# A change to a kernel

A Trainium2 kernel in raw Bass. Each change is traced through the code before it is run; then its result is given, and at the end why.

## The inputs

The reference program's inputs, by name, type and shape:

~~~text
L0_attn_x: float32 [8, 512, 128]
L0_attn_w_qkv: float32 [128, 384]
L0_attn_w_out: float32 [128, 128]
L0_ffn_router_w: float32 [7, 128]
L0_ffn_w_gate: float32 [7, 128, 512]
L0_ffn_w_up: float32 [7, 128, 512]
L0_ffn_w_down: float32 [7, 512, 128]
L0_ffn_sw_gate: float32 [1, 128, 512]
L0_ffn_sw_up: float32 [1, 128, 512]
L0_ffn_sw_down: float32 [1, 512, 128]
L1_attn_W_qkv: float32 [384, 128]
L1_attn_W_out: float32 [128, 128]
L1_ffn_gate_W: float32 [128, 8]
L1_ffn_gate_b: float32 [8]
L1_ffn_W1: float32 [8, 128, 256]
L1_ffn_b1: float32 [8, 256]
L1_ffn_W2: float32 [8, 256, 128]
L1_ffn_b2: float32 [8, 128]
L1_ffn_ln_gamma: float32 [128]
L1_ffn_ln_beta: float32 [128]
~~~

## The kernel

This version passes the check below. Parts that the changes do not touch are left out, as marked.

~~~python
import struct
from contextlib import ExitStack
import concourse.bass as bass
from concourse import mybir
F32 = mybir.dt.float32
BF16 = mybir.dt.bfloat16
U32 = mybir.dt.uint32
I32 = mybir.dt.int32
ALU = mybir.AluOpType
ACT = mybir.ActivationFunctionType
AX = mybir.AxisListType
P = 128
D = 128
S = 512
B = 8
NT = S // P
# ... lines 17 to 30 left out
EPS = 1e-5
# ... lines 32 to 138 left out
def attention(nc, X, const, w, scratch, causal, due=None, gate=None, routed=None):
# ... lines 140 to 142 left out
    U = 8 if causal else 10
    R = 2 if causal else NT + 1
    SMU = len(TILES) if causal else HG * NT
# ... lines 146 to 154 left out
    with nc.cleanup_on_exit(), ExitStack() as ctx:
        def sb(name, shape, dt=F32):
            return ctx.enter_context(nc.sbuf_tensor(L + name, shape, dt))
# ... lines 158 to 161 left out
        E = routed.E if causal else sb("e", [P, NE, 2 * S])
# ... lines 163 to 195 left out
        MT = MTF[:, 0:NT * MROWS].rearrange("p (t m) -> p t m", t=NT)
# ... lines 197 to 200 left out
        BOTH = sb("both", [P, 2, S])
        ON = BOTH[:, 0, :].rearrange("p (t d) -> p t d", t=NT)
        OT = BOTH[:, 1, :]
        NONES = 2 * NG if causal else 1
        ST = ctx.enter_context(nc.psum_tensor(L + "st", [P, 2, 2 * S], F32))
        SM = ctx.enter_context(nc.psum_tensor(L + "sm", [P, 2, S], F32))
        OA = ctx.enter_context(nc.psum_tensor(L + "oa", [P, S], F32))
        MI = ctx.enter_context(nc.psum_tensor(L + "mi", [P, S], F32))
        s_ones = sem("ones")
# ... lines 210 to 220 left out
        s_xt = sem("xt")
# ... lines 222 to 227 left out
        s_mx = sem("mx")
# ... lines 229 to 232 left out
        s_st = sem("st")
        s_ex = sem("ex")
        s_tri = sem("tri")
        s_pv = sem("pv")
        s_ev = sem("ev")
# ... lines 238 to 252 left out
        if causal:
# ... lines 254 to 260 left out
            s_tx, s_rx, s_up, s_sg, s_h, s_y, s_ys = (sem(n) for n in ("stx", "srx", "sup", "ssg", "sh", "sy", "sys"))
# ... lines 262 to 272 left out
        if gate:
# ... lines 274 to 281 left out
            s_gw = sem("gw")
# ... lines 283 to 293 left out
            s_r = sem("gr")
            s_gex = sem("gex")
            s_gpo = sem("gpo")
            s_gc = sem("gc")
# ... lines 298 to 300 left out
            s_sc = [sem(f"gsc{i}") for i in range(RING1)]
            s_pad = sem("gpad")
            marks = {}
# ... lines 304 to 310 left out
        if gate:
            experts = Experts(nc, const, gate, sb, sem, s_r, s_gw, marks, ST, SM, OA, MI, QS, KS, E)
        SLOTS = B * NG
        def loaded(b):
            return 16 * (2 * SPLIT * (b + 1) + (0 if causal else b))
# ... lines 316 to 322 left out
        def gating():
# ... lines 324 to 326 left out
            for q, (lo, hi) in enumerate(GROUPS):
# ... lines 328 to 330 left out
                for name, position, *part in plan:
                    yield NG * U * hi + position, (name, q, *part)
                for k, position in enumerate(at):
# ... lines 334 to 339 stand in the diff
            for name, ahead, *args in STEPS_W[g]:
                which = ahead + (b if name in SEQ else n)
                event = (name, which, *args)
                if 0 <= which < (B if name in SEQ else SLOTS) and event not in PROLOGUE_W:
                    yield event
        def slot(n):
# ... lines 346 to 403 left out
            for i in range(U):
# ... lines 405 to 411 left out
                if n and i >= CUT and n + 2 < SLOTS:
                    top = [("smax", n + 2, sum(EARLY[:i - CUT]) + j) for j in range(EARLY[i - CUT])]
                lead = 1 if causal else 0
                ev += top[:lead] + [("scores", n, i)] + top[lead:] + at.get(i, [])
# ... lines 416 to 422 stand in the diff
        order.append(("ready", 0))
        for n in range(SLOTS):
# ... lines 425 to 436 stand in the diff
                return MI[:, :]
            if causal and not b:
                return SM[:, int(name == "rot"), :]
            if name == "xT":
                return MI[:, :]
# ... lines 442 to 459 left out
        def walk(eng, handlers):
            turn = -1
            for e in order:
                turn += e[0] in BANK
                if e[0] == "ready" and eng is nc.tensor:
                    if causal:
                        eng.wait_ge(s_rope, 8)
                    else:
                        eng.wait_ge(s_mark, NT)
                    eng.wait_ge(s_init, 2 * NV)
                    eng.wait_ge(s_ones, NONES)
                if e[0] not in handlers:
                    continue
                own = e[0] in ("proj", "rot", "values") and e[1] == 0
                if e[0] in BANK and eng is nc.tensor and turn and not own:
                    eng.wait_ge(*emptied(turn - 1))
                of = (e[1],) if e[0] in SEQ else (e[1], e[1] % NG, e[1] // NG)
                handlers[e[0]](*of, turn, *e[2:])
# ... lines 478 to 487 left out
        block = ctx.enter_context(nc.Block())
        @block.vector
        def _(dve):
# ... lines 491 to 661 left out
            def g_norm(b, turn):
                if b == 0:
                    for j in range(2):
                        dve.tensor_copy(gate.BASE[:, 1, j, :], const["base"]).then_inc(s_gbase, 1)
# ... lines 666 to 675 left out
            def g_shift(b, turn):
# ... lines 677 to 680 left out
            def g_logits(b, turn):
# ... lines 682 to 687 left out
            def g_soft(q, turn, part):
                lo, hi = GROUPS[q]
                T = NT * (hi - lo)
# ... lines 691 to 697 left out
                def first(j):
# ... lines 699 to 720 left out
            def g_place(q, turn):
                lo, hi = GROUPS[q]
                T = NT * (hi - lo)
                dve.wait_ge(s_full, turns.index(("g_count", q)) + 1)
                base = gate.BASE[:, (q - 1) % 2]
                AT, EQ = gate.AT[:, :, 0:T, :], gate.EQ[:, :, 0:T, :]
                if q:
                    for b in range(*GROUPS[q - 1]):
                        dve.wait_ge(s_sc[b % RING1], 16 * NT * (b // RING1 + 1))
                st(dve.tensor_tensor, AT, counted(T)[:, :, 0:T, :],
                   base.rearrange("p j (a e) -> p j a e", a=1).broadcast_to([P, 2, T, TOP]), ALU.add)
                st.wait()
                dve.tensor_tensor(gate.BASE[:, q % 2], counted(T)[:, :, T, :], base, ALU.add).then_inc(s_gc, 1)
# ... lines 734 to 753 stand in the diff
                if not due and b == 0:
                    pe.wait_ge(s_c, 16)
                pe.wait_ge(s_ln, 2 * b + 2)
                for t in range(NT):
                    m = pe.transpose(bank(b, "xT", 0)[:, t * P:(t + 1) * P], xn[:, t, :], const["ident"])
                m.then_inc(s_full, 1)
            lent = {}
            def lend(b, side, second):
# ... lines 762 to 764 left out
                if b >= 2:
# ... lines 766 to 768 left out
                    pe.wait_ge(s_ex, U * n + 3 + second)
# ... lines 770 to 784 left out
            def turn_rows(i):
                pe.wait_ge(s_in[i % QUEUE0], 16 * (i // QUEUE0) + 16)
                if i:
                    pe.wait_ge(s_rx, i)
                pe.transpose(TX, XB[:, i % QUEUE0, 0:D], const["ident"]).then_inc(s_tx, 1)
            loaded_words = {}
            def routed_block(i, turn):
# ... lines 792 to 928 left out
            def sel(n, g, b, turn):
# ... lines 930 to 933 left out
            def heads_T(b, turn):
# ... lines 935 to 938 left out
            def out_proj(b, turn):
# ... lines 940 to 943 left out
            def g_turn(b, turn):
# ... lines 945 to 948 left out
            def g_logits(b, turn):
# ... lines 950 to 952 left out
                for t in range(NT):
                    m = pe.matmul(MI[:, t * TOP:(t + 1) * TOP], OT[:, t * P:(t + 1) * P], gate.GW[:, :], start=True,
                                  stop=True, skip_group_check=True)
                m.then_inc(s_full, 1)
            def g_count(q, turn):
# ... lines 958 to 971 stand in the diff
                if b:
                    act.wait_ge(s_vs, NV * b)
                lay(turn, bank(b, "xT", 0), xnT[:, :], s_xt)
            def norm_rows(b, turn):
                if causal and b >= 2:
                    act.wait_ge(s_shift, b - 1)
                    act.wait_ge(s_xt, b)
# ... lines 979 to 1006 left out
            def routed_block(i, turn):
# ... lines 1008 to 1041 left out
            def evac(n, g, b, turn):
# ... lines 1043 to 1064 left out
            def heads_T(b, turn):
# ... lines 1066 to 1068 left out
            def g_rows(b, turn):
                act.wait_ge(s_gsh, b + 1)
                room(act, b)
                for t in range(NT):
                    m = act.activation(ROWS[:, b % RING1 * NT + t, 0:D], X[:, b * NT + t, :], ACT.Identity,
                                       bias=gsh[:, b % 2, t:t + 1], scale=grs[:, b % 2, t:t + 1])
                m.then_inc(s_grow, 1)
                act.activation(ROWS[:, rows_of(b), IN_TOKEN].bitcast(U32), const["steps"][:, b * NT:(b + 1) * NT], ACT.Identity,
                               bias=const["row"]).then_inc(s_gtok, 1)
            def g_turn(b, turn):
                act.wait_ge(s_res, b + 1)
                lay(turn, MI[:, :], OT[:, :], s_gxt)
            def g_soft(q, turn, part):
                if part == 0:
                    T = NT * (GROUPS[q][1] - GROUPS[q][0])
                    act.wait_ge(s_r, marks["less", q])
                    act.activation(route.V[:, 0:T, :], route.V[:, 0:T, :], ACT.Exp).then_inc(s_gex, 1)
            def finish(b, turn):
                act.wait_ge(s_r, marks["padded"])
                for e in range(1, NE1, 2):
                    at = act.value_load(route.PAD[0:1, 0, e:e + 1], min_val=0, max_val=TOP * CAP - P)
                    act.dma_start(gate.rounds[0][bass.ds(at, P)], gate.ZE[:, 0:IN_ROW]).then_inc(s_pad, 16)
            def g_put(q, turn):
                act.wait_ge(s_r, marks["chosen", q])
                for k, b in enumerate(range(*GROUPS[q])):
# ... lines 1094 to 1106 stand in the diff
                if j and t == 0:
                    pool.wait_ge(s_yg[b % 4], 16 * 2 * NT * (b // 4) + (0 if b % 4 < 2 else 16 * NT))
                at = bass.IndirectOffsetOnAxis(ap=due[0][:, j, b * NT + t:b * NT + t + 1], axis=0)
                pool.indirect_dma_start(X[:, b * NT + t, :], None, due[1], at, compute_op=ALU.add
                                        ).then_inc(s_yg[b % 4], 16)
            def routed_block(i, turn):
# ... lines 1113 to 1151 left out
            def maxima(n, g, b, turn):
# ... lines 1153 to 1162 left out
                blocks = NM[:, 0:NT * HG, :].rearrange("p (w h) t -> p w (h t)", w=NT)
# ... lines 1164 to 1172 left out
                part = MT[:, :, :].rearrange("p t (s a h) -> p a s h t", s=SHIFTS, a=SPLIT)
# ... lines 1174 to 1223 left out
            def sel(n, g, b, turn):
# ... lines 1225 to 1242 left out
            def loads(part, turn):
# ... lines 1244 to 1250 left out
            def g_norm(b, turn):
# ... lines 1252 to 1258 left out
            def g_beta(b, turn):
# ... lines 1260 to 1264 left out
                pool.tensor_tensor(ROWS[:, rows_of(b), IN_XB:IN_XB + D], X[:, b * NT:(b + 1) * NT, :],
                                   across(gate.BE[:, :], [P, NT, D]), ALU.add).then_inc(s_gxb, 1)
            def g_put(q, turn):
                pool.wait_ge(s_r, marks["placed", q])
# ... lines 1269 to 1271 left out
            def scatter(b, turn, t):
# ... lines 1273 to 1276 left out
                    pool.wait_ge(s_gwt, b + 1)
                    pool.wait_ge(s_gnx, b + 1)
                k = (b - GROUPS[group_of(b)][0]) * NT + t
# ... lines 1280 to 1289 stand in the diff
                const["first"](sp, s_x, s_c, s_w)
                const["others"](sp)
            def parts_out(b, turn, side):
                if b:
                    sp.wait_ge(s_pt[side], NPT * (b + 1))
                if side == 0 and b >= 2:
                    for g in range(NG):
                        sp.wait_ge(s_rd[g], loaded(b - 2))
# ... lines 1298 to 1305 left out
            def stacks(b, turn, g):
# ... lines 1307 to 1320 left out
                for c in range(SPLIT):
                    part = scratch[b % 2, 1, c * DH:c * DH + rows_, heads, :]
                    sp.dma_start(KS[c * rows_:(c + 1) * rows_, heads, :], part).then_inc(s_rd[g], 16)
            def routed_block(i, turn):
# ... lines 1325 to 1328 left out
            def ones(b, turn, which, g=0):
# ... lines 1330 to 1342 left out
            def loads(part, turn):
# ... lines 1344 to 1347 left out
                if part == 1:
# ... lines 1349 to 1351 left out
                    sp.dma_start(gate.B2[0:1, :, :], gate.b2.rearrange("(a e) d -> a e d", a=1)).then_inc(s_gw, 16)
                    sp.dma_start(gate.GA[:, :], gate.gamma.partition_broadcast(P)).then_inc(s_gw, 16)
                    sp.wait_ge(s_gz, 3)
                    sp.dma_start(gate.rounds[0][SPARE * P:(SPARE + 1) * P], gate.ZE[:, 0:IN_ROW]).then_inc(s_gw, 16)
                    sp.dma_start(gate.rounds[1][SPARE * P:(SPARE + 1) * P], gate.ZE[:, :]).then_inc(s_gw, 16)
                if part == 2:
                    for side in range(2):
                        sp.wait_ge(s_pt[side], NPT * B)
                    sp.dma_start(gate.W2[:, :, :, :], gate.w2.rearrange("e (c h) d -> h e c d", h=P)).then_inc(s_gw, 16)
            def finish(b, turn):
                sp.wait_ge(s_r, marks["padded"])
                for e in range(0, NE1, 2):
                    at = sp.value_load(route.PAD[0:1, 0, e:e + 1], min_val=0, max_val=TOP * CAP - P)
                    sp.dma_start(gate.rounds[0][bass.ds(at, P)], gate.ZE[:, 0:IN_ROW]).then_inc(s_pad, 16)
                sp.wait_ge(s_gw, 16 * 7)
# ... lines 1367 to 1376 stand in the diff
    big = np.float32(1e30)
    freqs = (1.0 / np.float32(10000.0) ** (np.arange(0, DH, 2, dtype=np.float32) / DH)).astype(np.float32)
    angle = np.outer(freqs[(p % DH) // 2], np.arange(S, dtype=np.float32)).astype(np.float32)
    marks = np.zeros((P, NT), np.float32)
    for i in range(SPLIT):
        marks[MR0 + i:MR0 + NT * SPLIT:SPLIT] = np.eye(NT)
    parts = {
# ... lines 1384 to 1392 left out
        "base": np.tile((B * S + P) * np.arange(8, dtype=np.float32), (P, 1)),
# ... lines 1394 to 1396 left out
        "steps": np.tile(P * np.arange(B * NT, dtype=np.float32), (P, 1)),
        "upto": np.tile((np.arange(8)[None, :] <= np.arange(8)[:, None]).astype(np.float32).reshape(1, 64), (P, 1)),
        "block": np.tile(np.arange(72, dtype=np.float32), (P, 1)),
# ... lines 1400 to 1405 left out
    at, n = {}, 0
    for name, a in parts.items():
        at[name] = (n, n + a.shape[1])
        n += a.shape[1]
    return np.concatenate([a.astype(np.float32) for a in parts.values()], axis=1), at
def setup(nc, ctx, c_dram, at, x_dram, X, w0qkv, w0out, w1qkv, w1out, w1rot, s_late):
    def sb(name, shape, dt=F32):
        return ctx.enter_context(nc.sbuf_tensor(name, shape, dt))
    const = {}
    C = sb("const", [P, c_dram.shape[1]])
# ... lines 1416 to 1436 left out
    def first(sp, s_x, s_c, s_w):
# ... lines 1438 to 1448 left out
NE1 = 8
F1 = 256
HB1 = F1 // P
ROUNDS = 2
BOOST = 0.5
TOP = 8
# ... lines 1455 to 1461 left out
BLOCKS1 = 40
USED1 = 39
# ... lines 1464 to 1475 stand in the diff
FARBITS = 13
FAR = 1 << FARBITS
FW = F1 + HB1
LOADED = 8
IN_XB = D
IN_TOKEN, IN_W0, IN_W1, IN_NEXT = range(2 * D, 2 * D + 4)
# ... lines 1482 to 1484 left out
TT = B * NT
CAP = B * S + P
UN = 4
EBITS = 3
RBITS = 9
# ... lines 1490 to 1505 left out
def across(x, shape):
    return x.rearrange("p (a e) -> p a e", a=1).broadcast_to(shape)
class Routing:
    def __init__(self, nc, ctx, name, const, experts, together, blocks, tiles):
        def sb(n, shape, dt=F32):
            return ctx.enter_context(nc.sbuf_tensor(name + n, shape, dt))
        self.const, self.E, self.together, self.N, self.T = const, experts, together, blocks, tiles
# ... lines 1513 to 1518 left out
        self.HB = sb("HB", [P, self.sets, tiles, TOP], BF16)
# ... lines 1520 to 1522 left out
        self.PAD = sb("PAD", [P, self.sets, TOP], U32)
        self.CNT = sb("CNT", [P, TOP])
        self.GT = sb("GT", [P, TOP, TT])
        self.NB = sb("NB", [P, TOP])
        self.SQ = sb("SQ", [P, TOP, TOP])
        self.END = sb("END", [P, TOP])
        self.BEG = sb("BEG", [P, TOP])
        self.K = sb("K", [P, TOP])
        self.GE = sb("GE", [P, blocks, TOP])
        self.ON = sb("ON", [P, blocks, TOP])
        self.RJ = sb("RJ", [P, blocks, TOP])
        if together:
            self.EJ = sb("EJ", [P, blocks + 2 * UN])
            self.RB = sb("RB", [P, blocks])
            words = blocks // UN + 1
            self.WE = sb("WE", [P, words, UN + 2])
# ... lines 1539 to 1545 stand in the diff
        for j in range(2):
            best = self.BEST[:, j, lo:hi]
            st(dve.tensor_reduce, best, V, AX.X, ALU.max)
            st(dve.tensor_tensor, EQ, V, best.rearrange("p (t a) -> p t a", a=1).broadcast_to(wide), ALU.is_equal)
            st(dve.tensor_tensor, EQ, EQ, across(self.const["column_less"], wide), ALU.mult)
# ... lines 1551 to 1561 left out
    def count(self, pe, PO, sem, lo, hi):
        for i in range(self.sets):
            T = PO.shape[2] - 1
# ... lines 1565 to 1571 left out
    def place(self, st, dve, PO, lo, hi, bases):
        wide = [P, hi - lo, TOP]
        AT, EQ = self.AT[:, lo:hi, :], self.EQ[:, lo:hi, :]
        for j in range(2):
            if j < self.sets:
                st(dve.tensor_tensor, AT, PO[:, j, lo:hi, :], across(bases[j], wide), ALU.add)
# ... lines 1578 to 1598 stand in the diff
        st(dve.tensor_tensor, ON, ON, GE, ALU.subtract)
        yield
# ... lines 1601 to 1613 stand in the diff
        def sb(name, shape, dt=F32):
            return ctx.enter_context(nc.sbuf_tensor("a" + name, shape, dt))
        self.rows, self.results = rows, results
        self.E = sb("e", [P, 2 * HG, 2 * S])
# ... lines 1618 to 1620 left out
        self.TAB = sb("tab", [P, BLOCKS0 // UN + 1], I32)
# ... lines 1622 to 1624 left out
        at = QUEUE0 * OUT_ROW
# ... lines 1626 to 1629 left out
def route_and_share(nc, X, const, routed, SLOT, rows_dram, router, gate, up, down, sgate, sup, sdown):
# ... lines 1631 to 1634 left out
    with nc.cleanup_on_exit(), ExitStack() as ctx:
        def sb(name, shape, dt=F32):
            return ctx.enter_context(nc.sbuf_tensor("a" + name, shape, dt))
        def sem(name):
            return nc.alloc_semaphore(name="a" + name)
        def ps(name, shape):
            return ctx.enter_context(nc.psum_tensor("a" + name, shape, F32))
        route = Routing(nc, ctx, "a", const, NE0, True, BLOCKS0, TT)
        RT = sb("rt", [P, NE0])
        ROWS = sb("rows", [P, 2, TT, OUT_ROW])
        XT = sb("xT", [P, B * S])
# ... lines 1646 to 1652 left out
        BLOCK = sb("block", [P, 2, TT])
        TOKEN = sb("token", [P, 2, TT])
        HL = sb("hl", [P, RING, P])
        HB = sb("hb", [P, RING, BLOCKS0])
# ... lines 1657 to 1661 left out
        HT = sb("ht", [P, 3, S])
        G = ps("g", [P, 2, S])
        U = ps("u", [P, 2, S])
        Y = ps("y", [P, NT * D])
        TP = ps("tp", [P, S])
        RB = ps("rb", [P, S])
        INV = RB[:, TT * TOP:TT * TOP + BLOCKS0]
        RB = RB[:, 0:TT * TOP].rearrange("p (t e) -> p t e", e=TOP)
        PO = ps("po", [P, S])
        WORDS = PO[:, S - BLOCKS0:S]
        PO = PO[:, 0:(TT + 1) * TOP].rearrange("p (a t e) -> p a t e", a=1, e=TOP)
# ... lines 1673 to 1675 left out
        s_first = sem("first")
# ... lines 1677 to 1683 left out
        s_xt = sem("xt")
        s_rb = sem("rb")
        s_r = sem("r")
# ... lines 1687 to 1692 left out
        s_rows = sem("rows")
        s_gu = sem("gu")
        s_sg = sem("sg")
        s_h = sem("h")
        s_y = sem("y")
        s_c = sem("c")
        K, SH = HB0, NE0
        TH = TT // 2
        marks = {}
# ... lines 1702 to 1775 left out
        def walk(handlers):
            for event in events():
                if event[0] in handlers:
                    handlers[event[0]](*event[1:])
        block = ctx.enter_context(nc.Block())
# ... lines 1781 to 1786 left out
                    st(dve.tensor_scalar, TOKEN[:, j, :], const["steps"], const["row"], float(j * B * S), ALU.add,
                       ALU.add)
# ... lines 1789 to 1859 left out
                st(dve.tensor_tensor, route.ON[:, :, :], const["block"][:, 0:BLOCKS0].rearrange("p (j a) -> p j a", a=1)
                   .broadcast_to(shape), across(route.END[:, :], shape), ALU.is_equal)
# ... lines 1862 to 1878 left out
                    dve.tensor_scalar(HB[:, m % RING, :], const["block"][:, 0:BLOCKS0], BLOCK[:, j, t:t + 1], TOKEN[:, j, t:t + 1],
                                      ALU.is_equal, ALU.mult).then_inc(s_hb, 1)
# ... lines 1881 to 1997 left out
        def _(pool):
# ... lines 1999 to 2019 left out
class Gate:
    def __init__(self, nc, ctx, const, routed, rounds, goals, gate_w, gate_b, w1, b1, w2, b2, gamma, beta):
        def sb(name, shape, dt=F32):
            return ctx.enter_context(nc.sbuf_tensor("b" + name, shape, dt))
# ... lines 2024 to 2035 left out
        self.BASE = sb("base", [P, 2, 2, TOP])
        self.COUNT = sb("count", [P, 2, TOP])
        self.AT = sb("at", [P, 2, 2 * NT, TOP])
        self.EQ = sb("eq", [P, 2, 2 * NT, TOP])
        self.route = Routing(nc, ctx, "b", const, NE1, False, BLOCKS1, 2 * NT)
# ... lines 2041 to 2043 left out
        both = self.W2[:, :, :, :].rearrange("p e c d -> p (e c d)").rearrange("p (k s n) -> p k s n", k=2, s=2)
# ... lines 2045 to 2048 left out
class Experts:
    def __init__(self, nc, const, gate, sb, sem, s_r, s_gw, marks, ST, SM, OA, MI, QS, KS, E):
        self.nc, self.const, self.gate, self.goals, self.marks = nc, const, gate, gate.goals, marks
        self.s_r, self.s_gw = s_r, s_gw
        K = self.K = 8
        stacks = [x[:, :, :].rearrange("p h s -> p (h s)").bitcast(F32) for x in (QS, KS)]
# ... lines 2055 to 2060 left out
        self.XT = flat[:, ends[0]:ends[1]].rearrange("p (i n) -> p i n", i=2)
        self.WS = flat[:, ends[1]:ends[2]].rearrange("p (i n) -> p i n", i=3)
        self.HT = flat[:, ends[2]:ends[3]].rearrange("p (i c n) -> p i c n", i=2, c=HB1)
        self.stats = sb("bstats", [P, 4, 6])
        self.mv = sb("bmv", [P, K, 2])
        self.std = sb("bstd", [P, K])
# ... lines 2067 to 2075 stand in the diff
        self.s_h = [sem(f"bsh{c}") for c in range(HB1)]
        self.s_bo, self.s_pad = sem("bsbo"), sem("bspad")
        self.s_bn, self.s_mv, self.s_sd, self.s_rs, self.s_u, self.s_o, self.s_eps, self.s_root = (
            sem("bs" + n) for n in ("bn", "mv", "sd", "rs", "u", "o", "eps", "root"))
    def R(self, i, lo, hi):
        x, at = self.places[i % QUEUE1]
        return x[:, at + lo:at + hi]
    def z0(self, i):
# ... lines 2084 to 2115 stand in the diff
            if j < N:
                dve.wait_ge(self.s_y, n + 1)
                dve.scalar_tensor_tensor(self.z0(n), Y[n % 2], self.R(n, IN_W1, IN_W1 + 1), self.z0(n), ALU.mult, ALU.add
                                         ).then_inc(self.s_z, 1)
            if i > 1:
                dve.wait_ge(self.s_mv, k + 1)
                dve.scalar_tensor_tensor(self.z0(m), self.z0(m), mv[:, k % K, 0:1], self.gate.GA[:, :], ALU.subtract,
                                         ALU.mult).then_inc(self.s_u, 1)
            if j < N:
                dve.wait_ge(self.s_z, n + 1)
                dve.bn_stats(stats[:, j % 4, :], self.z0(n)).then_inc(self.s_bn, 1)
            if i > 1:
                dve.wait_ge(self.s_sd, k + 1)
                dve.reciprocal(rstd[:, k % K:k % K + 1], std[:, k % K:k % K + 1]).then_inc(self.s_rs, 1)
            if j < N:
                dve.wait_ge(self.s_bn, j + 1)
                dve.bn_aggr(mv[:, j % K, :], stats[:, j % 4, :]).then_inc(self.s_mv, 1)
            if i > 1:
                dve.wait_ge(self.s_rs, k + 1)
# ... lines 2135 to 2163 stand in the diff
        _, W2, B2 = self.gate.flat()
# ... lines 2165 to 2178 stand in the diff
                                      start=True, stop=True)
                    m.then_inc(self.s_up, 1)
# ... lines 2181 to 2187 stand in the diff
                    pe.matmul(Y[j % 2], self.const["ones"], B2[:, bass.ds(e * D, D)], start=True, stop=False)
                    for c in range(HB):
                        pe.wait_ge(self.s_h[c], j + 1)
# ... lines 2191 to 2208 stand in the diff
                    if i < 0 and r:
                        act.wait_ge(self.s_eps, 1)
# ... lines 2211 to 2230 stand in the diff
                pool.wait_ge(self.s_bo, i + 1)
            to = IN_TOKEN if r else IN_NEXT
            at = bass.IndirectOffsetOnAxis(ap=self.R(n, to, to + 1).bitcast(U32), axis=0)
            pool.indirect_dma_start(self.goals[r], at, self.z0(n) if r else self.R(n, 0, MID_ROW), None,
                                    bounds_check=B * S - 1 if r else ROWS1 - 1, oob_is_err=False
                                    ).then_inc(self.s_out[n % QUEUE1], 16)
def build(nc, c, x, w0qkv, w0out, router, gate, up, down, sgate, sup, sdown, w1qkv, w1out, gate_w, gate_b, w1, b1, w2, b2,
          gamma, beta, w1rot, out):
    at = constants()[1]
# ... lines 2240 to 2242 left out
        const, attn0, attn1 = setup(nc, ctx, c, at, x, X, w0qkv, w0out, w1qkv, w1out, w1rot, s_late)
        parts = nc.dram_tensor("qk_parts", [2, 2, COPIES[1] * DH, H, S], BF16).ap()
        attention(nc, X, const, attn0, parts, False)
        rows = nc.dram_tensor("rows_0", [2 * B * S, OUT_ROW], F32).ap()
# ... lines 2247 to 2258 left out
def kernel(**inputs):
# ... lines 2260 to 2266 left out
    turned = np.ascontiguousarray(arrays["L1_attn_W_qkv"].T)
# ... lines 2268 to 2278 left out
~~~

## The check

Each version is built for the chip and then run in the instruction-level simulator with its race detector on. The run must end, and the outputs must be finite and agree with the reference within bounds. A version can fail by a data race, a semaphore race, a deadlock, NaN or inf, wrong values, a read of memory that it has not written, or a refusal by the build. The simulator fills memory that was never written with NaN and refuses most reads of bytes that still belong to an earlier tile.

## Change 1, to the kernel above

~~~diff
--- before.py
+++ after.py
@@ -334,6 +334,8 @@
                     yield NG * U * hi + position, ("scatter", lo + k // NT, k % NT)
             for part, position in enumerate(LOADS_PLAN):
                 yield position, ("loads", part)
+            for part, position in enumerate(SOONER_PLAN):
+                yield position, ("g_early", SOONER_GROUP, part)
         gated = list(gating()) if gate else []
         def slot_w(n):
             b, g = divmod(n, NG)
@@ -416,7 +418,7 @@
             return ev
         SEQ = {"block", "pow", "cast", "ones", "marks", "fill", "results", "early", "norm_stats", "norm_rows", "xT", "proj", "rot", "join", "part1", "left1", "part2", "left2",
                "parts_out", "stacks", "values", "vcopy", "heads_T", "out_proj", "loads", "g_norm", "g_shift", "g_rows", "g_turn",
-               "g_logits", "g_beta", "g_soft", "g_count", "g_place", "g_put", "scatter", "finish"}
+               "eblock", "g_early", "g_logits", "g_beta", "g_soft", "g_count", "g_place", "g_put", "scatter", "finish"}
         BANK = {"xT", "values", "rows", "sel", "heads_T", "out_proj", "g_turn", "g_logits", "g_count"}
         BANK |= set() if causal else {"proj"}
         order = list(prologue_c() if causal else PROLOGUE_W)
@@ -425,12 +427,15 @@
             order += slot(n)
         rest = [("pv", SLOTS - 1, r) for r in range(R)]
         rest += [("evac", SLOTS - 1), ("sel", SLOTS - 1), ("heads_T", B - 1), ("out_proj", B - 1)]
-        order += [e for e in rest if e not in order]
         if gate:
             b, q = B - 1, len(GROUPS) - 1
-            order += [("g_norm", b), ("g_shift", b), ("g_rows", b), ("g_turn", b), ("g_logits", b), ("g_beta", b)]
-            order += [("g_soft", q, part) for part in range(6)] + [("g_count", q), ("g_place", q), ("g_put", q)]
-            order += [("scatter", b, t) for t in range(NT)] + [("finish", 0)]
+            rest += [("g_norm", b), ("g_shift", b), ("g_rows", b), ("g_turn", b), ("g_logits", b), ("g_beta", b)]
+            rest += [("g_soft", q, part) for part in range(6)] + [("g_count", q), ("g_place", q), ("g_put", q)]
+            rest += [("scatter", b, t) for t in range(NT)] + [("finish", 0)]
+            for name, i in AMONG:
+                k = [e[0] for e in rest].index(name)
+                rest.insert(k, ("eblock", i))
+        order += [e for e in rest if e not in order]
         turns = [e for e in order if e[0] in BANK]
         def bank(b, name, which):
             if b and (name == "values" or not causal):
@@ -734,20 +739,31 @@
                 st(dve.tensor_tensor, EQ, AT, route.HB[:, :, 0:T, :], ALU.mult)
                 st(dve.tensor_reduce, route.DEST[:, :, 0:T], EQ, AX.X, ALU.add)
                 marks["placed", q] = st(dve.tensor_copy, route.IDX[:, :, 0:T], route.DEST[:, :, 0:T])
+            sooner = []
+            def g_early(q, turn, part):
+                if part == 0:
+                    dve.wait_ge(s_gc, q + 1)
+                    sooner.append(route.table(st, dve, SOONER, gate.BASE[:, q % 2, 0, :], EARLY1))
+                if next(sooner[0], None):
+                    marks["table", SOONER] = st.n
             def finish(b, turn):
                 last = (len(GROUPS) - 1) % 2
                 dve.wait_ge(s_gc, len(GROUPS))
                 marks["padded"] = st(dve.tensor_copy, route.PAD[:, :, :], gate.BASE[:, last, :, :])
                 for j in range(2):
                     st(dve.tensor_tensor, gate.COUNT[:, j, :], gate.BASE[:, last, j, :], const["base"], ALU.subtract)
-                for _ in route.table(st, dve, 0, gate.COUNT[:, 0, :]):
+                for _ in route.table(st, dve, 0, gate.COUNT[:, 0, :], USED1 - EARLY1):
                     pass
                 marks["table", 0] = st.n
+            passes = experts.vector(dve, st) if gate else ()
+            def eblock(i, turn):
+                next(passes)
             walk(dve, dict(block=routed_block, cast=cast, ones=ones, norm_stats=norm_stats, norm_rows=norm_rows, proj=proj, rot=rot, join=join, left1=left1, left2=left2, smax=smax, maxima=maxima,
                            sel=sel, out_proj=out_proj, g_norm=g_norm, g_shift=g_shift, g_logits=g_logits, g_soft=g_soft,
-                           g_place=g_place, finish=finish))
+                           g_place=g_place, finish=finish, g_early=g_early, eblock=eblock))
             if gate:
-                experts.vector(dve, st)
+                for _ in passes:
+                    pass
         @block.tensor
         def _(pe):
             def xT(b, turn):
@@ -958,14 +974,18 @@
                 pe.wait_ge(s_r, marks["chosen", q])
                 T = NT * (GROUPS[q][1] - GROUPS[q][0])
                 route.count(pe, counted(T), s_full, 0, T)
+            passes = experts.tensor(pe) if gate else ()
+            def eblock(i, turn):
+                if i == 0:
+                    pe.wait_ge(s_ex, U * SLOTS)
+                    pe.wait_ge(s_mx, SMU * SLOTS)
+                    pe.wait_ge(s_gw, 16 * 7)
+                next(passes)
             walk(pe, dict(block=routed_block, xT=xT, proj=proj, rot=rot, values=values, smax=smax, rows=rows, scores=scores, pv=pv,
-                          sel=sel, heads_T=heads_T, out_proj=out_proj, g_turn=g_turn, g_logits=g_logits, g_count=g_count))
+                          sel=sel, heads_T=heads_T, out_proj=out_proj, g_turn=g_turn, g_logits=g_logits, g_count=g_count, eblock=eblock))
             if gate:
-                pe.wait_ge(s_ex, U * SLOTS)
-                pe.wait_ge(s_mx, SMU * SLOTS)
-                pe.wait_ge(s_ev, SLOTS)
-                pe.wait_ge(s_gw, 16 * 7)
-                experts.tensor(pe)
+                for _ in passes:
+                    pass
         @block.scalar
         def _(act):
             def xT(b, turn):
@@ -1094,13 +1114,18 @@
                     act.activation(ROWS[:, rows_of(b), IN_W0:IN_W0 + 2],
                                    route.BEST[:, :, k * NT:(k + 1) * NT].rearrange("p j t -> p t j"), ACT.Copy
                                    ).then_inc(s_gwt, 1)
+            passes = experts.scalar(act) if gate else ()
+            def eblock(i, turn):
+                if i == 0:
+                    act.wait_ge(s_gw, 16 * 7)
+                    act.wait_ge(s_pv, R * SLOTS - 1)
+                next(passes)
             walk(act, dict(block=routed_block, norm_rows=norm_rows, xT=xT, proj=proj, part1=part1, part2=part2, values=values, marks=ring_marks, maxima=maxima,
                            rows=rows, scores=scores, evac=evac, heads_T=heads_T, g_rows=g_rows, g_turn=g_turn, g_soft=g_soft,
-                           g_put=g_put, finish=finish))
+                           g_put=g_put, finish=finish, eblock=eblock))
             if gate:
-                act.wait_ge(s_gw, 16 * 7)
-                act.wait_ge(s_pv, R * SLOTS)
-                experts.scalar(act)
+                for _ in passes:
+                    pass
         @block.gpsimd
         def _(pool):
             def results(b, turn, t, j):
@@ -1280,10 +1305,14 @@
                 at = bass.IndirectOffsetOnAxis(ap=route.IDX[:, 0, k:k + 1], axis=0)
                 pool.indirect_dma_start(gate.rounds[0], at, ROWS[:, b % RING1 * NT + t, :], None
                                         ).then_inc(s_sc[b % RING1], 16)
+            passes = experts.pool(pool) if gate else ()
+            def eblock(i, turn):
+                next(passes)
             walk(pool, dict(block=routed_block, pow=power, proj=proj, ones=ones, results=results, early=early, fill=fill, norm_rows=norm_rows, join=join, left1=left1, left2=left2, vcopy=vcopy, sel=sel, maxima=maxima, scores=scores,
-                            loads=loads, g_norm=g_norm, g_beta=g_beta, g_put=g_put, scatter=scatter))
+                            loads=loads, g_norm=g_norm, g_beta=g_beta, g_put=g_put, scatter=scatter, eblock=eblock))
             if gate:
-                experts.pool(pool)
+                for _ in passes:
+                    pass
         @block.sync
         def _(sp):
             if not due:
@@ -1367,10 +1396,17 @@
                 for i in range(RING1):
                     sp.wait_ge(s_sc[i], 16 * NT * len(range(i, B, RING1)))
                 sp.wait_ge(s_pad, 16 * NE1)
-            walk(sp, dict(block=routed_block, parts_out=parts_out, ones=ones, stacks=stacks, rows=rows, loads=loads, finish=finish))
+            passes = experts.sync(sp) if gate else ()
+            def eblock(i, turn):
+                if i == 0:
+                    sp.wait_ge(s_st, U * SLOTS)
+                    for b in range(GROUPS[SOONER_GROUP][1] - RING1, GROUPS[SOONER_GROUP][1]):
+                        sp.wait_ge(s_sc[b % RING1], 16 * NT * (b // RING1 + 1))
+                    next(passes)
+            walk(sp, dict(block=routed_block, parts_out=parts_out, ones=ones, stacks=stacks, rows=rows, loads=loads, finish=finish, eblock=eblock))
             if gate:
-                sp.wait_ge(s_st, U * SLOTS)
-                experts.sync(sp)
+                for _ in passes:
+                    pass
 def constants():
     import numpy as np
     p = np.arange(P)
@@ -1464,12 +1500,19 @@
 LATER = 11
 SOON1 = 4
 QUEUE1 = 16
+SOONER = 2
+EARLY1 = 10
+AMONG = (("evac", 0), ("sel", 1), ("heads_T", 2), ("out_proj", 3), ("g_norm", 4), ("g_norm", 5), ("g_rows", 6), ("g_turn", 7),
+         ("g_logits", 8), ("g_logits", 9), ("g_logits", 10))
+SEGMENTS = ((0, EARLY1, SOONER, 0), (EARLY1, USED1 - EARLY1, 0, 0), (USED1, USED1, 1, 1))
 RING1 = 3
 GROUPS = ((0, 2), (2, 4), (4, 6), (6, 7), (7, 8))
 ROWS_PLAN = (("g_norm", 10), ("g_shift", 12), ("g_rows", 13), ("g_turn", 14), ("g_logits", 15), ("g_beta", 19))
 PAIR_PLAN = ((("g_soft", 21, 0), ("g_soft", 22, 1), ("g_soft", 24, 2), ("g_soft", 27, 3), ("g_soft", 28, 4), ("g_soft", 30, 5), ("g_count", 33), ("g_place", 34), ("g_put", 37)), (39, 43, 47, 48, 48, 50, 53, 55))
 SINGLE_PLAN = ((("g_soft", 20, 0), ("g_soft", 21, 1), ("g_soft", 22, 2), ("g_soft", 23, 3), ("g_soft", 25, 4), ("g_soft", 25, 5), ("g_count", 27), ("g_place", 26), ("g_put", 28)), (29, 30, 31, 31))
 LOADS_PLAN = (36, 68, 228)
+SOONER_GROUP = 2
+SOONER_PLAN = (231, 233, 234, 236, 237, 238, 239, 241, 242)
 OUT_W = D
 OUT_ROW = D + 1
 RING = 8
@@ -1539,7 +1582,8 @@
             self.WF = sb("WF", [P, words])
         else:
             self.ER = sb("ER", [P, 2, blocks])
-            self.TAB = sb("TAB", [P, 2, 2, blocks], I32)
+            self.TAB = sb("TAB", [P, 3, 2, blocks], I32)
+            self.TAKEN = sb("TAKEN", [P, TOP])
     def choose(self, st, dve, lo, hi):
         wide = [P, hi - lo, TOP]
         V, EQ, LOW, HOT = self.V[:, lo:hi, :], self.EQ[:, lo:hi, :], self.LOW[:, lo:hi], self.HOT[:, :, lo:hi, :]
@@ -1578,21 +1622,36 @@
             st(dve.tensor_tensor, EQ, AT, self.HOT[:, j, lo:hi, :], ALU.mult)
             st(dve.tensor_reduce, self.DEST[:, j, lo:hi], EQ, AX.X, ALU.add)
         return st(dve.tensor_copy, self.IDX[:, :, lo:hi], self.DEST[:, :, lo:hi])
-    def table(self, st, dve, i, total):
-        E, N, const = self.E, self.N, self.const
-        st(dve.tensor_copy, self.CNT[:, :], total)
+    def table(self, st, dve, i, total, N):
+        E, const = self.E, self.const
+        if i == SOONER:
+            st(dve.tensor_tensor, self.CNT[:, :], total, const["base"], ALU.subtract)
+        else:
+            st(dve.tensor_copy, self.CNT[:, :], total)
         st(dve.tensor_tensor, self.GT[:, :, :], self.CNT[:, :].rearrange("p (e a) -> p e a", a=1).broadcast_to(
-            [P, TOP, TT]), across(const["steps"], [P, TOP, TT]), ALU.is_gt)
+            [P, TOP, TT]), across(const["steps"], [P, TOP, TT]), ALU.is_ge if i == SOONER else ALU.is_gt)
+        if i == SOONER:
+            yield
         st(dve.tensor_reduce, self.NB[:, :], self.GT[:, :, :], AX.X, ALU.add)
+        if i == SOONER:
+            st(dve.tensor_scalar, self.NB[:, :], self.NB[:, :], -1.0, None, ALU.add)
+        elif i == 0:
+            st(dve.tensor_tensor, self.NB[:, :], self.NB[:, :], self.TAKEN[:, :], ALU.subtract)
         st(dve.tensor_tensor, self.SQ[:, :, :], across(self.NB[:, :], [P, TOP, TOP]),
            const["upto"].rearrange("p (a e) -> p a e", a=TOP), ALU.mult)
         st(dve.tensor_reduce, self.END[:, :], self.SQ[:, :, :], AX.X, ALU.add)
         st(dve.tensor_tensor, self.BEG[:, :], self.END[:, :], self.NB[:, :], ALU.subtract)
         yield
         st(dve.tensor_tensor, self.K[:, :], const["base_block"], self.BEG[:, :], ALU.subtract)
+        if i == SOONER:
+            st(dve.tensor_scalar, self.TAKEN[:, :], self.BEG[:, :], -1.0, float(N), ALU.mult, ALU.add)
+            st(dve.scalar_tensor_tensor, self.TAKEN[:, :], self.TAKEN[:, :], 0.0, self.NB[:, :], ALU.max, ALU.min)
+            yield
+        elif i == 0:
+            st(dve.tensor_tensor, self.K[:, :], self.K[:, :], self.TAKEN[:, :], ALU.add)
         shape = [P, N, E]
         block = const["block"][:, 0:N].rearrange("p (j a) -> p j a", a=1).broadcast_to(shape)
-        GE, ON, RJ = (x[:, :, 0:E] for x in (self.GE, self.ON, self.RJ))
+        GE, ON, RJ = (x[:, 0:N, 0:E] for x in (self.GE, self.ON, self.RJ))
         st(dve.tensor_tensor, GE, block, across(self.END[:, 0:E], shape), ALU.is_ge)
         yield
         st(dve.tensor_tensor, ON, block, across(self.BEG[:, 0:E], shape), ALU.is_ge)
@@ -1601,13 +1660,13 @@
         st(dve.tensor_tensor, RJ, block, across(self.K[:, 0:E], shape), ALU.add)
         st(dve.tensor_tensor, RJ, RJ, ON, ALU.mult)
         yield
-        EJ, RB = self.ER[:, 0, :], self.ER[:, 1, :]
+        EJ, RB = self.ER[:, 0, 0:N], self.ER[:, 1, 0:N]
         st(dve.tensor_reduce, EJ, GE, AX.X, ALU.add)
         st(dve.tensor_scalar, EJ, EJ, float(TOP - 1), None, ALU.min)
         yield
         st(dve.tensor_reduce, RB, RJ, AX.X, ALU.add)
         st(dve.scalar_tensor_tensor, RB, GE[:, :, E - 1], float(SPARE), RB, ALU.mult, ALU.add)
-        n = st(dve.tensor_copy, self.TAB[:, i, :, :], self.ER[:, :, :])
+        n = st(dve.tensor_copy, self.TAB[:, i, :, 0:N], self.ER[:, :, 0:N])
         yield n
 class Routed:
     def __init__(self, nc, ctx, const, rows, results):
@@ -2067,9 +2126,9 @@
         self.rstd = sb("brstd", [P, K])
         self.eps = sb("beps", [P, 1])
         self.root = sb("broot", [P, 1])
-        self.UP = ST[:, :, :].rearrange("p i (c s) -> p i c s", c=HB1)
-        self.TX = (SM[:, 0, 0:P], MI[:, 0:P])
-        self.Y = (SM[:, 1, 0:D], OA[:, 0:D])
+        self.UP = ST[:, :, 0:HB1 * P].rearrange("p i (c s) -> p i c s", c=HB1)
+        self.TX = tuple(ST[:, i, S:S + P] for i in range(2))
+        self.Y = tuple(SM[:, i, 0:D] for i in range(2))
         self.s_in = [sem(f"bin{q}") for q in range(QUEUE1)]
         self.s_out = [sem(f"bout{q}") for q in range(QUEUE1)]
         self.s_tx, self.s_xt, self.s_up, self.s_y, self.s_z = (sem("bs" + n) for n in ("tx", "xt", "up", "y", "z"))
@@ -2084,32 +2143,41 @@
         return self.R(i, Z0, Z0 + D)
     def bias(self, i, c):
         return self.WS[:, i % 3, F1 + c:F1 + c + 1]
-    def loaded(self, engine, r, k, i, below):
+    def loaded(self, engine, segment, k, i, below):
+        _, count, table, _ = segment
         return self.nc.values_load_multi_w_load_instructions(
-            self.gate.route.TAB[0:1, r, k, i:min(i + LOADED, USED1)], engines=[engine], min_val=0, max_val=below - 1,
+            self.gate.route.TAB[0:1, table, k, i:min(i + LOADED, count)], engines=[engine], min_val=0, max_val=below - 1,
             skip_runtime_bounds_check_because="the table is a sum of one-hot terms over experts and regions, clamped"
         )[1]
-    def experts(self, engine, r, i):
-        return self.loaded(engine, r, 0, i, NE1)
+    def experts(self, engine, segment, i):
+        return self.loaded(engine, segment, 0, i, NE1)
     def vector(self, dve, st):
-        N, Q, K = USED1, QUEUE1, self.K
+        Q, K = QUEUE1, self.K
         HT, UP, Y, mv, stats, std, rstd = self.HT, self.UP, self.Y, self.mv, self.stats, self.std, self.rstd
-        dve.memset(self.eps[:, :], EPS).then_inc(self.s_eps, 1)
-        later = self.gate.route.table(st, dve, 1, self.gate.COUNT[:, 1, :])
-        for i in range(N + 1):
-            next(later, None)
-            if i < N:
-                dve.wait_ge(self.s_up, i + 1)
-                dve.tensor_scalar(HT[:, i % 2, 0, :], UP[:, i % 2, 0, 0:P], self.bias(i, 0), 0.0, ALU.add,
-                                  ALU.max).then_inc(self.s_h[0], 1)
-            if i > 0:
-                j = i - 1
-                x, y = self.R(j, 0, D), Y[j % 2]
-                dve.wait_ge(self.s_y, j + 1)
-                dve.scalar_tensor_tensor(self.z0(j), y, self.R(j, IN_W0, IN_W0 + 1), x, ALU.mult, ALU.add
-                                         ).then_inc(self.s_z, 1)
-                dve.scalar_tensor_tensor(x, y, BOOST, x, ALU.mult, ALU.add).then_inc(self.s_bo, 1)
+        for first, count, table, r in SEGMENTS[:2]:
+            later = None
+            if table != SOONER:
+                dve.memset(self.eps[:, :], EPS).then_inc(self.s_eps, 1)
+                later = self.gate.route.table(st, dve, 1, self.gate.COUNT[:, 1, :], USED1)
+            for i in range(count + 1):
+                n = first + i
+                if later:
+                    next(later, None)
+                if i < count:
+                    dve.wait_ge(self.s_up, n + 1)
+                    dve.tensor_scalar(HT[:, n % 2, 0, :], UP[:, n % 2, 0, 0:P], self.bias(n, 0), 0.0, ALU.add,
+                                      ALU.max).then_inc(self.s_h[0], 1)
+                if i > 0:
+                    j = n - 1
+                    x, y = self.R(j, 0, D), Y[j % 2]
+                    dve.wait_ge(self.s_y, j + 1)
+                    dve.scalar_tensor_tensor(self.z0(j), y, self.R(j, IN_W0, IN_W0 + 1), x, ALU.mult, ALU.add
+                                             ).then_inc(self.s_z, 1)
+                    dve.scalar_tensor_tensor(x, y, BOOST, x, ALU.mult, ALU.add).then_inc(self.s_bo, 1)
+                if table == SOONER:
+                    yield
         self.marks["table", 1] = st.n
+        N = USED1
         for i in range(1, N + 2):
             j, k = i - 1, i - 2
             n, m = N + j, N + k
@@ -2135,29 +2203,32 @@
                 dve.scalar_tensor_tensor(self.z0(m), self.z0(m), rstd[:, k % K:k % K + 1], self.R(m, IN_XB, IN_XB + D),
                                          ALU.mult, ALU.add).then_inc(self.s_o, 1)
     def sync(self, sp):
-        N, Q = USED1, QUEUE1
+        Q = QUEUE1
         rows, route = self.gate.rounds, self.gate.route
-        for r in range(ROUNDS):
+        for segment in SEGMENTS:
+            first, count, table, r = segment
             width = MID_ROW if r else IN_ROW
-            for i in range(N):
-                n = r * N + i
+            for i in range(count):
+                n = first + i
                 if i % LOADED == 0:
                     if i == 0:
-                        sp.wait_ge(self.s_r, self.marks["table", r])
-                    regions = self.loaded(mybir.EngineType.SP, r, 1, i, 1 << RBITS)
+                        sp.wait_ge(self.s_r, self.marks["table", table])
+                    regions = self.loaded(mybir.EngineType.SP, segment, 1, i, 1 << RBITS)
                 if i == 0 and r:
                     sp.wait_ge(self.s_pad, 16 * NE1)
                     for q in range(Q):
-                        sp.wait_ge(self.s_out[q], 16 * len(range(q, N, Q)))
+                        sp.wait_ge(self.s_out[q], 16 * len(range(q, first, Q)))
                 if n >= Q:
                     sp.wait_ge(self.s_out[n % Q], 16 * (n // Q))
                 at = regions[i % LOADED] * P
                 sp.dma_start(self.R(n, 0, width), rows[r][bass.ds(at, P)]).then_inc(self.s_in[n % Q], 16)
-                if r == 0 and i % 4 == 3 and i // 4 < NE1:
-                    at = sp.value_load(route.PAD[0:1, 1, i // 4:i // 4 + 1], min_val=0, max_val=TOP * CAP - P)
+                if table == 0 and i % 3 == 2 and i // 3 < NE1:
+                    at = sp.value_load(route.PAD[0:1, 1, i // 3:i // 3 + 1], min_val=0, max_val=TOP * CAP - P)
                     sp.dma_start(rows[1][bass.ds(at, P)], self.gate.ZE[:, :]).then_inc(self.s_pad, 16)
+            if table == SOONER:
+                yield
         for q in range(Q):
-            sp.wait_ge(self.s_out[q], 16 * len(range(q, ROUNDS * N, Q)))
+            sp.wait_ge(self.s_out[q], 16 * len(range(q, ROUNDS * USED1, Q)))
     def tensor(self, pe):
         N, Q, HB = USED1, QUEUE1, HB1
         XT, WS, HT, UP, Y = self.XT, self.WS, self.HT, self.UP, self.Y
@@ -2165,14 +2236,15 @@
         def turn_rows(n):
             pe.wait_ge(self.s_in[n % Q], 16 * (n // Q) + 16)
             pe.transpose(self.TX[n % 2], self.R(n, 0, D), self.const["ident"]).then_inc(self.s_tx, 1)
-        for r in range(ROUNDS):
-            pe.wait_ge(self.s_r, self.marks["table", r])
-            turn_rows(r * N)
-            for i in range(N + 1):
-                n = r * N + i
-                if i + 1 < N:
+        for segment in SEGMENTS:
+            first, count, table, r = segment
+            pe.wait_ge(self.s_r, self.marks["table", table])
+            turn_rows(first)
+            for i in range(count + 1):
+                n = first + i
+                if i + 1 < count:
                     turn_rows(n + 1)
-                if i < N:
+                if i < count:
                     pe.wait_ge(self.s_xt, n + 1)
                     for c in range(HB):
                         m = pe.matmul(UP[:, n % 2, c, 0:P], WS[:, n % 3, c * P:(c + 1) * P], XT[:, n % 2, :],
@@ -2181,7 +2253,7 @@
                 if i > 0:
                     j = n - 1
                     if (i - 1) % LOADED == 0:
-                        known = self.experts(mybir.EngineType.PE, r, i - 1)
+                        known = self.experts(mybir.EngineType.PE, segment, i - 1)
                     e = known[(i - 1) % LOADED]
                     if j > 1:
                         pe.wait_ge(self.s_z if j - 2 >= N else self.s_bo, j - 1)
@@ -2191,18 +2263,21 @@
                         m = pe.matmul(Y[j % 2], HT[:, j % 2, c, :], W2[:, bass.ds(e * HB * D + c * D, D)],
                                       start=False, stop=(c == HB - 1))
                     m.then_inc(self.s_y, 1)
+                if table == SOONER:
+                    yield
     def scalar(self, act):
-        N, K, HB = USED1, self.K, HB1
+        K, HB = self.K, HB1
         XT, WS, HT, UP, mv, std, eps = self.XT, self.WS, self.HT, self.UP, self.mv, self.std, self.eps
         W1, _, _ = self.gate.flat()
-        for r in range(ROUNDS):
-            act.wait_ge(self.s_r, self.marks["table", r])
-            for i in range(-1, N + 2):
-                n = r * N + i
-                if i + 1 < N:
+        for segment in SEGMENTS:
+            first, count, table, r = segment
+            act.wait_ge(self.s_r, self.marks["table", table])
+            for i in range(-1, count + 2):
+                n = first + i
+                if i + 1 < count:
                     j = n + 1
                     if (i + 1) % LOADED == 0:
-                        known = self.experts(mybir.EngineType.Activation, r, i + 1)
+                        known = self.experts(mybir.EngineType.Activation, segment, i + 1)
                     if j > 2:
                         act.wait_ge(self.s_y, j - 2)
                     act.copy(WS[:, j % 3, :], W1[:, bass.ds(known[(i + 1) % LOADED] * FW, FW)])
@@ -2211,20 +2286,24 @@
                         act.activation(self.root[:, :], eps[:, :], ACT.Sqrt, bias=eps[:, :]).then_inc(self.s_root, 1)
                     act.wait_ge(self.s_tx, j + 1)
                     act.copy(XT[:, j % 2, :], self.TX[j % 2]).then_inc(self.s_xt, 1)
-                if 0 <= i < N:
+                if 0 <= i < count:
                     act.wait_ge(self.s_up, n + 1)
                     for c in range(0 if r else 1, HB):
                         act.activation(HT[:, n % 2, c, :], UP[:, n % 2, c, 0:P], ACT.Relu, bias=self.bias(n, c)
                                        ).then_inc(self.s_h[c], 1)
-                if r and 0 <= i - 2 < N:
+                if r and 0 <= i - 2 < count:
                     j = i - 2
                     act.wait_ge(self.s_mv, j + 1)
                     act.activation(std[:, j % K:j % K + 1], mv[:, j % K, 1:2], ACT.Sqrt, bias=eps[:, :]
                                    ).then_inc(self.s_sd, 1)
+                if table == SOONER and 0 <= i <= count:
+                    yield
     def pool(self, pool):
         N = USED1
         for n in range(ROUNDS * N):
             r, i = divmod(n, N)
+            if n <= EARLY1:
+                yield
             if r:
                 pool.wait_ge(self.s_o, i + 1)
             else:
~~~

### Trace

1. The hunks in order.
- `gating`: adds nine `g_early` events for group 2, at positions 231 to 242.
- `SEQ` gains `eblock` and `g_early`.
- `rest`: the gate tail joins it, and eleven `eblock` events are inserted by `AMONG`.
- DVE: `g_early` builds the early table from `gate.BASE` (`s_gc`, `marks["table", 2]`); `finish` builds table 0 with 29 blocks.
- PE: waits move into `eblock` 0; `s_ev >= SLOTS` is dropped.
- ACT: waits move into `eblock` 0; `s_pv` falls to `R * SLOTS - 1`.
- Pool and SP: generators; SP `eblock` 0 waits on `s_st` and `s_sc`.
- Constants: `SOONER` 2, `EARLY1` 10, `SEGMENTS` (0,10), (10,29), (39,39).
- `TAB` grows to 3 tables; `TAKEN` is new; `table` takes `N`.
- PSUM: `UP`, `TX` both in `ST`; `Y` in `SM`.
- `vector`, `sync`, `tensor`, `scalar` loop by segment and yield; `pool` keeps its loop over n and yields.

2. Order of the tail. Each insert goes just before the first event of that name, so the order is: pv..., e0, evac, e1, sel, e2, heads_T, e3, out_proj, e4, e5, g_norm, g_shift, e6, g_rows, e7, g_turn, e8, e9, e10, g_logits, ..., finish. Yields: DVE and PE yield for i = 0..10 (11). ACT yields for `0 <= i <= count` (11). Pool yields at n = 0..10 (11). SP yields once and calls `next` once. No generator runs dry.

3. `g_early` steps. With `i == SOONER` the yields are: after `GT`, after `BEG`, after `TAKEN`, after `GE`, after the `ON` subtract, after `RJ`, after `EJ`, and `yield n`: eight visible ones. Nine parts are planned. Lines 1601 onward continue straight into `RJ`, so the count is 8; part 7 sets the mark and part 8 gets `None` from `next(..., None)`. The mark exists before PE, ACT and SP are traced, since the vector block comes first.

4. Early table values. `BASE[:, 0, 0, :]` after group 2 minus `base` gives counts c. `is_ge` against `steps` 0, 128, ... counts floor(c/128)+1, minus 1 gives full blocks only. `TAKEN = min(max(10 - BEG, 0), NB)`. Table 0 subtracts `TAKEN` from `NB` and adds it to `K`, so it resumes behind them. Group 2 ends at batch 6: 3072 tokens over 8 experts give at least 24 - 8 + 1 = 17 full blocks, above 10. The total is at most 39 blocks, so 29 remain. `BASE[:, 0]` is rewritten by `g_place` of q = 4, in the tail; `g_early` read it at position 231 and later DVE table steps followed through `st`. The read is behind `dve.wait_ge(s_gc, q + 1)`.

5. Rows read early. SP waits for b in range(3, 6): `s_sc[0] >= 128`, `s_sc[1] >= 128`, `s_sc[2] >= 128` (16·4·2). That covers batches 0 to 5. Can batch 6 fill `s_sc[0]` past 128 first? `g_place` of q = 3 waits `s_sc[b % RING1]` only for b = 4, 5, but `g_place` of q = 2 waited for b = 2, 3, so `s_sc[0]` stood at 128 before batch 6 scattered. Later scatters go to rows at or above `BASE`, outside the full blocks; they are indirect writes at disjoint rows.

6. PSUM banks. `ST` is [P, 2, 1024] fp32: two banks per i. `UP[:, i, c, 0:P]` now is `ST[:, i, c*128:(c+1)*128]`, columns 0 to 255, so c = 0 and c = 1 lie in one bank. Before, `UP` split 1024 columns by `c=HB1` into 512 each, one bank per c. `TX[i]` is columns 512 to 639, the second bank. `Y[i]` is `SM` bank i.

7. Readers of `UP` in round 0. DVE: `dve.wait_ge(self.s_up, n + 1)` then `tensor_scalar` from `UP[:, n % 2, 0, 0:P]`. ACT: `act.wait_ge(self.s_up, n + 1)` then, for `range(0 if r else 1, HB)` with r = 0, `activation` from `UP[:, n % 2, 1, 0:P]`. For n = 0: PE writes both chunks, `s_up` reaches 1, and both engines are released by that increment. DVE reads columns 0 to 127 and ACT columns 128 to 255 of `ST[:, 0]`, same bank, all 128 partitions. Does anything order the two? ACT's earlier waits in that trip are `s_y` (j > 2) and `s_tx`, from PE; DVE waits only on `s_up`. `s_h[0]` and `s_h[1]` are waited on by PE. The left-out lines 2211 on are printed in the diff and hold no DVE wait for r = 0. Nothing orders them, for n = 0, 5 or 38. The Trainium skill, page "PSUM — Partial Sum Buffer", states that two engines on one bank and quadrant at once collide, ScalarE read with VectorE read included, even at disjoint columns. This is an unordered PSUM bank conflict on every block of round 0.

8. Is it reached? ACT e0: waits `s_gw` 112, `s_pv`, the table mark, copies `WS` for j = 0, waits `s_tx` 1, copies `XT`, then j = 1 with `s_tx` 2, then `s_up` 1. PE e0: `turn_rows(0)`, `turn_rows(1)`, `s_xt` 1, matmuls, `s_up` 1. SP e0 supplies `s_in`. `s_gw >= 112` needs loads part 2 at position 228, ahead of e0 on SP. No cycle shows; DVE e0 and ACT e0 both read `UP[:, 0]`.

9. The lowered wait. `act.wait_ge(s_pv, R * SLOTS - 1)` leaves the last `pv` uncovered while ACT writes `WS` and `XT`, carved from `flat`. Which part of `E` these alias, and which part the last `pv` reads, is left out. PE's e0 transposes come after the last `pv` in its queue, and `XT` waits on `s_tx`; the first `WS` copy does not. A possible earlier race, of the same class.

10. The dropped `s_ev`. It guarded `OA`, which `Y` no longer uses. `SM` for `Y` is covered by `s_mx >= SMU * SLOTS`, and `ST` by `s_ex`. `MI` is left to the attention tail. `TX[n % 2]` reuse: `turn_rows(n + 1)` follows the wait `s_xt >= n` of the previous trip, which covers ACT's copy of block n-1.

11. Remaining places. Pad DMAs: `table == 0`, i = 2, 5, ..., 23, eight within 29 blocks, matching `16 * NE1`. `s_out` waits use `range(q, 39, Q)` as before. SP e0 loads blocks 0 to 9 into `places` after `s_st`. `memset` of `eps` runs once, in segment 1. `later` gets 30 `next` calls, more than its yields. Segment 1 loads at i = 24 read `24:29`, written since N = 29. Pool runs block n-1 at e(n) and waits `s_bo` n, which DVE gives at its e(n). The `act.copy` in e10 is skipped as `i + 1 < count` fails. Whether `sel` or `evac` use `SM` or `ST` is left out.

12. Weighing. The counts, tables and waits close. The shared bank of step 7 is unordered on every schedule and is met at block 0; step 9 may add an earlier race of the same kind. The forecast is a data race: DVE and ACT read one `ST` bank with no order between them.

Verdict before the run: it fails with a data race (chance of passing: 17 in 100).

### Result

The version failed with a data race.

~~~text
PsumBankConflict: PSUM bank conflict (core 0): Activation READ(cst) and the earlier DVE READ(cst) both use PSUM bank 0, partitions 0-31, and nothing orders them: the earlier instruction is DVE instruction #2287 and engine Activation is only synchronized with DVE instructions through #2281.
Prior Instruction I-14812 : DVE TensorScalarPtr wait:S[cbsup]>=1 out=[dt.float32@ae_set+1030:[[8192, 128], [1, 128]]] in=[dt.float32@cst_set:[[2048, 128], [1, 128]], dt.float32@ae_set+512:[[8192, 128], [1, 1]], 0] op0=AluOpType.add reverse0=False op1=AluOpType.max reverse1=False apply_transpose=False is_tensor_scalar_addr=False is_scalar_tensor_tensor=False is_tensor_tensor_scan=False negate_second_output=False  update:S[cbsh0]++1
Current Instruction I-28542 : ACT Activation wait:S[cbsup]>=1 out=[dt.float32@ae_set+1158:[[8192, 128], [1, 128]]] in=[dt.float32@cst_set+128:[[2048, 128], [1, 128]], dt.float32@ae_set+513:[[8192, 128], [1, 1]], 1, 0] func=ActivationFunctionType.Relu  update:S[cbsh1]++1
Prior Instruction Traceback:
  File
~~~

## Trying a fix

Step 7 found it: I-14812 (DVE, `cst_set`) and I-28542 (ACT, `cst_set+128`) both wait only `S[cbsup]>=1`; ACT knows DVE through #2281, not #2287. The new `UP` slice set it off. ACT must wait for `s_h[0]`; six banks cannot separate `UP`, `TX` and `Y`.

~~~diff
--- before.py
+++ after.py
@@ -2289,4 +2289,6 @@
                 if 0 <= i < count:
                     act.wait_ge(self.s_up, n + 1)
+                    if not r:
+                        act.wait_ge(self.s_h[0], n + 1)
                     for c in range(0 if r else 1, HB):
                         act.activation(HT[:, n % 2, c, :], UP[:, n % 2, c, 0:P], ACT.Relu, bias=self.bias(n, c)
~~~

The DVE read of block n now ends before ACT reads that bank, and PE rewrites it only after both `s_h` counts. No cycle arises: DVE raises `s_h[0]` at the head of the same `eblock`, needing only `s_up`. In round 1 ACT reads both chunks alone. The left-out uses of `SM`, `ST` and `E` in the tail, with the lowered `s_pv`, could still hide a second race, so passing is likely but not sure. Chance of passing: 66 in 100.

The patched version passed the check.

The run confirms that the wait on `s_h[0]` orders the two reads and that no second fault followed; the patched version was not run on a chip. It cures the fault and keeps the change, giving up the overlap of the DVE and ACT reads in round 0. "ACT must wait for `s_h[0]`" is too strong: a DVE wait on `s_h[1]` before its read would order the two reads as well. "six banks cannot separate" is false: `UP` takes four, leaving one each for `TX` and `Y`, each then without its second buffer. The forecast's doubt rested on left-out uses.

## Why change 1 failed

The deciding rule is in the message and in the Trainium skill, "PSUM — Partial Sum Buffer": two engines must not use one bank and quadrant at once, reads at disjoint columns included. The two reads stand unordered in the original kernel too, where `ST[:, :, :]` put chunk 1 at column 512, in the next bank. A chip would be harmed whenever the reads overlap (not run): the page reports error 1004 and that colliding readers mostly get wrong data.

The trace in hindsight. The forecast before the change was right; steps 6 and 7 decided it. Step 9 rested on left-out aliasing of `E`; its possible race was not the one reported, and the patched version, which leaves that wait alone, passed the race detector. Steps 10 and 11 rested on left-out uses of `SM`, `ST` and `OA`; the failing run stopped at the conflict, and the patched version, with the same banks, ran past it and passed.

To carry over. When a change repacks a PSUM view, compute the bank of each slice (512 fp32 columns per bank) and list the engines that touch it. Two engines whose accesses nothing orders, as when one semaphore value releases both, need different banks, different quadrants or waits that order them, even for reads at disjoint columns.
